# A change to a kernel

A Trainium2 kernel in raw Bass. Each change is traced through the code before it is run; then its result is given, and at the end why.

## The kernel

This version passes the check below. Parts that the changes do not touch are left out, as marked.

~~~python
from contextlib import ExitStack
import numpy as np
import concourse.bass as bass
from concourse import mybir
F32 = mybir.dt.float32
BF16 = mybir.dt.bfloat16
I32 = mybir.dt.int32
U32 = mybir.dt.uint32
F32R = mybir.dt.float32r
ACT = mybir.ActivationFunctionType
ALU = mybir.AluOpType
AX = mybir.AxisListType
B, T, D = 2, 2048, 256
NTOK = B * T
P = 128
KT = D // P
CH = 512
TPC = CH // P
NCH = NTOK // CH
CPS = T // CH
NT = NTOK // P
H0, DH = 16, 16
HG = 4
NS = B * H0 // HG
JT = T // P
VW = 32
SPLIT = 3
Q_PARTS = (0, 0, 1, 1, 0, 2)
K_PARTS = (0, 1, 0, 1, 2, 0)
QROWS = DH * len(Q_PARTS)
EPS = 1e-5
MASKED = -1e30
# ... lines 33 to 37 left out
ST = 512
SPT = ST // P
# ... lines 40 to 46 left out
REGION = NTOK + ST
NSLOT = E1 * REGION + ST
ZW = SPT * D
# ... lines 50 to 53 left out
    def __init__(self, engine, sem, start=0):
        self.engine, self.sem, self.start, self.n = engine, sem, start, 0
    def add(self, instruction):
        instruction.then_inc(self.sem, 1)
        self.n += 1
# ... lines 59 to 63 left out
def first(i):
    return isinstance(i, int) and i == 0
def at(i, step, n):
    return slice(i * step, i * step + n) if isinstance(i, int) else bass.ds(i * step, n)
class Mem:
    of_stage, cleared = [], []
    def __init__(self, nc, stack):
        self.nc, self.stack = nc, stack
    def sb(self, name, shape, dt=F32):
        return self.stack.enter_context(self.nc.sbuf_tensor(name, shape, dt))
    def ps(self, name, shape, dt=F32):
        return self.stack.enter_context(self.nc.psum_tensor(name, shape, dt))
    def sem(self, name):
        taken = self.nc.alloc_semaphore(name)
        Mem.of_stage.append(taken)
        return taken
SA, CA, GA, SB_, CB, GB = range(6)
def modulation(nc, a, k):
    with ExitStack() as stack:
        m = Mem(nc, stack)
        wm = m.sb("wm", [P, 2, KT, 6 * D])
        cT = m.sb("cT", [P, 2, KT, B])
# ... lines 86 to 92 stand in the diff
        product, copied, own = m.sem("mod_product"), m.sem("mod_copied"), m.sem("mod_own")
        x_loaded = [m.sem(f"x_loaded{b}") for b in range(B)]
        LOADS = 6
        with nc.Block() as block:
            @block.gpsimd
            def _(pool):
                for b in range(B):
                    pool.dma_start(k.x[:, b * JT:(b + 1) * JT, :],
                                   a["x"][b * T:(b + 1) * T, :].rearrange("(t p) d -> p t d", p=P)).then_inc(x_loaded[b], 16)
            @block.sync
            def _(sp):
                sp.dma_start(cT[:, 0, :, :], a["cT0"]).then_inc(loaded, 16)
                sp.dma_start(cT[:, 1, :, :], a["cT1"]).then_inc(loaded, 16)
# ... lines 106 to 112 stand in the diff
                act.wait_ge(loaded, 16 * LOADS)
                nc.scalar.activation(silu_c[:, :, :, :], cT[:, :, :, :], ACT.Silu).then_inc(c_ready, 1)
                n = 0
                for layer in range(2):
                    for b in range(B):
                        for half in range(3):
                            act.wait_ge(product, n + 1)
                            nc.scalar.activation(
                                k.mods[layer][:, b, 2 * half:2 * half + 2, :],
                                pm[:, n % 2, :].rearrange("p (s d) -> p s d", s=2), ACT.Copy).then_inc(copied, 1)
# ... lines 123 to 140 left out
            def _(dve):
                nc.vector.memset(ones[:, :], 1.0).then_inc(ones_set, 1)
                dve.wait_ge(ones_set, 1)
# ... lines 144 to 149 left out
                for b in range(B):
                    dve.wait_ge(x_loaded[b], 16)
                    with dve.Fori(b * JT, (b + 1) * JT) as t:
                        nc.vector.bn_stats(out=k.stats[:, at(t, 1, 1), :].rearrange("p o s -> p (o s)"),
                                           in_=k.x[:, at(t, 1, 1), :].rearrange("p o d -> p (o d)"))
# ... lines 155 to 161 stand in the diff
                        own_n.add(nc.vector.tensor_scalar(mods[:, :, which, :], mods[:, :, which, :], 1.0, None, ALU.add))
def guard_gates(nc, k, own, sign, mag):
    for mods in k.mods:
        for which in (GA, GB):
            gate = mods[:, :, which, :]
# ... lines 167 to 205 left out
def projections(nc, a, k):
    with ExitStack() as stack:
# ... lines 208 to 222 left out
        h_ready, turned, hT_high, hT_ready = m.sem("a_h_ready"), m.sem("a_turned"), m.sem("a_hT_high"), m.sem("a_hT_ready")
# ... lines 224 to 228 left out
        own, ones_set = m.sem("a_own"), m.sem("a_ones_set")
# ... lines 230 to 241 left out
        with nc.Block() as block:
# ... lines 243 to 267 left out
                def add(i, qk):
                    pool.wait_ge(qk_taken, 4 * i + 2 * qk + 2)
                    if not first(i):
                        pool.wait_ge(last_part, 2 * i + qk - 1)
                    nc.gpsimd.tensor_tensor(rem[:, qk, :, :], rot[:, qk, 0, :, :], rot[:, qk, 1, :, :],
                                            ALU.add).then_inc(rot_ready, 1)
# ... lines 274 to 330 left out
            def _(act):
# ... lines 332 to 342 left out
                def split(i, qk):
                    act.wait_ge(rot_ready, 2 * i + qk + 1)
                    if not first(i):
                        act.wait_ge(parts_stored[qk], 16 * SPLIT * i)
                    nc.scalar.activation(parts[:, qk, 0, :, :], rem[:, qk, :, :], ACT.Copy).then_inc(rounded, 1)
                    act.wait_ge(rem_ready, 2 * i + qk + 1)
                    nc.scalar.activation(parts[:, qk, 1, :, :], rem[:, qk, :, :], ACT.Copy).then_inc(rounded, 1)
# ... lines 350 to 356 left out
                for cols in columns:
                    nc.scalar.activation(w[:, HI, :, cols], raw[:, :, cols], ACT.Copy).then_inc(w_high, 1)
# ... lines 359 to 361 left out
            def _(pe):
                def turn(i):
# ... lines 364 to 370 left out
                    last.then_inc(turned, 1)
# ... lines 372 to 403 left out
UNITS = sum(TPC * (c + 1) for c in range(CPS))
NBUF = 3
# ... lines 406 to 429 stand in the diff
        o_taken, o_turned, att_ready = m.sem("o_taken"), m.sem("o_turned"), m.sem("att_ready")
# ... lines 431 to 446 stand in the diff
        assert (NS - 2) % NBUF == 0
        def ends_chunk(u):
            c, i, bank, hp = max_units[u]
            return (i, bank, hp) == (TPC - 1, c, HG // 2 - 1)
        def all_stages(engine, stage):
            stage(0, 0, True, 1)
            with engine.Fori(0, (NS - 2) // NBUF) as turn:
# ... lines 454 to 468 stand in the diff
                    src = k.qk_scr[qk, part][at(s, HG * DH, HG * DH), columns].rearrange("(h d) t -> d h t", h=HG)
                    engine.dma_start(dst[DH * g:DH * (g + 1), s % NBUF, :, columns], src).then_inc(loaded, 16)
        def load_values(engine, s, loaded):
            engine.dma_start(va[:, s % NBUF, :, :], k.v_scr[s, :, :, :]).then_inc(loaded, 16)
# ... lines 473 to 492 stand in the diff
                    n = CPS * s + c
                    sp.wait_ge(max_rows_ready, n + 1)
                    sp.dma_start(k.max_scr[c % 2], max_rows[:, c % 2, :]).then_inc(max_stored, 16)
                    sp.wait_ge(max_stored, 16 * n + 16)
                    if not first(n):
                        sp.wait_ge(max_placed, 16 * n)
                    sp.dma_start(qa[QROWS:QROWS + SPLIT, buf, :, c * CH:(c + 1) * CH],
                                 k.max_scr[c % 2].rearrange("(o h) t -> o h t", o=SPLIT)).then_inc(max_placed, 16)
                def stage(s, buf, more, loads):
                    for n in range(UNITS):
                        turned = maxima_turned_at(s, n, more)
# ... lines 504 to 506 left out
                load_stage(sp, 0, slice(T // 2, T), stage0_rest_loaded)
                load_values(sp, 0, stage0_rest_loaded)
                for c in range(2):
                    place(0, 0, c)
# ... lines 511 to 671 stand in the diff
                    step = Count(dve, own, MAX_OWN * n)
                    dve.wait_ge(max_taken, NMAX * s + sum(ends_chunk(u) * (u + 1) for u in range(NMAX) if max_units[u][0] == c))
                    if not first(n):
                        dve.wait_ge(max_turned, n)
                    part = [max_parts[:, :, q, :].rearrange("p i h -> p h i") for q in range(SPLIT)]
                    step.step(nc.vector.tensor_reduce(out=row_max[:, :, :], in_=tile_max[:, :, :, 0:c + 1],
                                                      op=ALU.max, axis=AX.X))
                    step.step(nc.vector.tensor_scalar(part[0], row_max[:, :, :], -1.0, None, ALU.mult))
                    step.step(nc.vector.scalar_tensor_tensor(out=max_rest[:, :, :], in0=row_max[:, :, :], scalar=-1.0,
                                                             in1=part[0], op0=ALU.mult, op1=ALU.subtract))
# ... lines 682 to 692 stand in the diff
                        k.x[:, at(b * JT + c * TPC, 1, TPC), at(s % (H0 // HG), HG * DH, HG * DH)]
                        .rearrange("p u (h d) -> p u h d", h=HG),
                        o[:, :, :, 0:DH], recip[:, :, :].unsqueeze(3).to_broadcast([P, TPC, HG, DH]),
# ... lines 696 to 720 stand in the diff
        w = m.sb("wo", [P, KT, D])
        xin = m.sb("o_xin", [P, 2, TPC, D])
# ... lines 723 to 726 left out
        p_o = m.ps("o_po", [P, TPC, D])
        w_loaded, still_ready = m.sem("o_w_loaded"), m.sem("o_still_ready")
        x_loaded = [m.sem(f"o_x_loaded{n}") for n in range(2)]
        turned, aT_ready, product = m.sem("o_turned_"), m.sem("o_aT_ready"), m.sem("o_product")
        scaled, x1_ready = m.sem("o_scaled"), m.sem("o_x1_ready")
        with nc.Block() as block:
            @block.sync
            def _(sp):
                def load(i, par):
                    sp.dma_start(xin[:, par, :, :],
                                 a["x"][at(i, CH, CH), :].rearrange("(u p) d -> p u d", p=P)).then_inc(x_loaded[par], 16)
# ... lines 738 to 745 left out
            def _(act):
                def chunk(i):
                    if not first(i):
                        act.wait_ge(turned, i)
                    nc.scalar.activation(still[:, :, :], k.x[:, at(i, TPC, TPC), :], ACT.Copy).then_inc(still_ready, 1)
                    act.wait_ge(turned, i + 1)
                    if not first(i):
                        act.wait_ge(product, i)
                    nc.scalar.activation(aT[:, :, :], p_t[:, :, :], ACT.Copy).then_inc(aT_ready, 1)
# ... lines 755 to 758 left out
            def _(pe):
                def chunk(i):
# ... lines 761 to 765 left out
                    last.then_inc(turned, 1)
# ... lines 767 to 792 left out
def top1_experts(nc, a, k):
# ... lines 794 to 796 left out
    with ExitStack() as stack:
# ... lines 798 to 811 left out
        loaded = m.sem("c_loaded")
        w_high, w_ready = m.sem("c_w_high"), m.sem("c_w_ready")
        h_centered, h_scaled, h_ready = m.sem("c_h_centered"), m.sem("c_h_scaled"), m.sem("c_h_ready")
        turned, hT_high, hT_ready, gate_psum = m.sem("c_turned"), m.sem("c_hT_high"), m.sem("c_hT_ready"), m.sem("c_gate_psum")
        picked, onehot_ready, expert_psum = m.sem("c_picked"), m.sem("c_onehot_ready"), m.sem("c_expert_psum")
# ... lines 817 to 822 stand in the diff
            tile(1, 1, 2)
            with engine.Fori(1, NT // 2 - 1) as i:
# ... lines 825 to 830 left out
        with nc.Block() as block:
            @block.sync
            def _(sp):
                sp.dma_start(raw_gate[:, :, :], a["gateT"].rearrange("(k p) n -> p k n", p=P)).then_inc(loaded, 16)
# ... lines 835 to 840 stand in the diff
                    pool.wait_ge(h_centered, t + 1)
# ... lines 842 to 870 left out
            def _(act):
                def round_hT(t, par):
                    act.wait_ge(turned, t + 1)
                    nc.scalar.activation(hT[:, par, HI, :, :], p_t[:, :, :], ACT.Copy).then_inc(hT_high, 1)
                def tile(t, par, more):
# ... lines 876 to 880 left out
                    for e in range(HALF, E0):
                        act.wait_ge(expert_psum, BANKS * t + e // EPB + 1)
                        nc.scalar.activation(terms[:, e - HALF, :], p_e[:, e // EPB, (e % EPB) * D:(e % EPB + 1) * D],
                                             ACT.Copy, scale=onehot[:, par, e:e + 1]).then_inc(taken_act, 1)
                act.wait_ge(loaded, 16 * LOADS)
                nc.scalar.activation(gate[:, HI, :, :], raw_gate[:, :, :], ACT.Copy).then_inc(w_high, 1)
                for bank in range(BANKS):
                    nc.scalar.activation(bank_of(w, HI, bank), raw[:, :, bank * CH:(bank + 1) * CH], ACT.Copy).then_inc(w_high, 1)
# ... lines 889 to 891 left out
            def _(pe):
                def turn(t, par):
# ... lines 894 to 898 left out
                    last.then_inc(turned, 1)
# ... lines 900 to 910 left out
                def experts(t, par, bank):
                    if first(t):
                        pe.wait_ge(w_ready, bank + 2)
                    elif bank < BANKS // 2:
                        pe.wait_ge(taken_dve, HALF * (t - 1) + EPB * (bank + 1))
                    else:
                        pe.wait_ge(taken_act, HALF * (t - 1) + EPB * (bank - BANKS // 2 + 1))
# ... lines 918 to 930 left out
            def _(dve):
# ... lines 932 to 960 left out
                def tile(t, par, more):
# ... lines 962 to 971 left out
                    if more:
                        rest_of_hT(t + 1, 1 - par)
                    if not first(t):
# ... lines 975 to 980 stand in the diff
                center(1, 1)
# ... lines 982 to 985 left out
def layer1(nc, a, k):
    with ExitStack() as stack:
# ... lines 988 to 994 left out
        iota, later, ones = m.sb("r_iota", [P, E1]), m.sb("r_later", [P, P]), m.sb("r_ones", [P, P])
# ... lines 996 to 1021 left out
        count, nhalf, both = m.sb("r_count", [P, E1]), m.sb("r_nhalf", [P, E1]), m.sb("r_both", [P, 2, E1])
        ends, start = m.sb("r_ends", [P, 2, 2, E1]), m.sb("r_start", [P, 2, E1])
        base, tail_f = m.sb("r_base", [P, 2, E1]), m.sb("r_tail_f", [P, E1])
# ... lines 1025 to 1028 left out
        zeros = u_sb[:, 0, 0, :]
# ... lines 1030 to 1032 left out
        p_o = m.ps("d_po", [P, TPC, D])
# ... lines 1034 to 1043 left out
        turned, copied = m.sem("l_turned"), m.sem("l_copied")
# ... lines 1045 to 1067 left out
        with nc.Block() as block:
# ... lines 1069 to 1092 left out
            def _(pool):
# ... lines 1094 to 1096 left out
                def bias_rows(j):
# ... lines 1098 to 1100 left out
                    rows = h[:, j // B % 2, j % B, :, :]
# ... lines 1102 to 1247 left out
            def _(pe):
# ... lines 1249 to 1280 left out
                def scores(j):
                    if j == 0:
                        pe.wait_ge(small_loaded, 16 * SMALL_LOADS)
                    pe.wait_ge(copied, turn_no[2, j] + 1)
                    if j >= B:
                        pe.wait_ge(ranked, j // B)
                    for u in range(TPC):
                        for kt in range(KT):
                            last = nc.tensor.matmul(p_l[:, j % 2, u, :], zT[:, j % 2, kt, u * P:(u + 1) * P],
                                                    w_l[:, kt, :], start=kt == 0, stop=kt == KT - 1)
                    last.then_inc(logit_psum, 1)
# ... lines 1292 to 1333 left out
            def _(dve):
# ... lines 1335 to 1370 left out
                def weigh(j):
# ... lines 1372 to 1374 left out
                    rows = xn_all[:, rows_of(j), :]
# ... lines 1376 to 1400 left out
                def residual(c, n):
                    j = B * c + n
                    hh, x = h[:, c % 2, n, :, :], k.x[:, rows_of(j), :]
# ... lines 1404 to 1413 left out
                def spread(j):
                    rows = rows_of(j)
# ... lines 1416 to 1576 left out
def routed_experts(nc, a, k):
    with ExitStack() as stack:
# ... lines 1579 to 1595 left out
        turned, xT_high, xT_ready = m.sem("f_turned"), m.sem("f_xT_high"), m.sem("f_xT_ready")
# ... lines 1597 to 1606 left out
        def piece(q, one, two):
            which, n = pieces[q]
# ... lines 1609 to 1617 left out
        with nc.Block() as block:
            @block.sync
            def _(sp):
                def load(t):
                    size, par = SIZES[t], t % 2
                    if t:
                        sp.wait_ge(turned, t)
                    row = sp.value_load(k.rows[0:1, t:t + 1], min_val=0, max_val=NSLOT - ST)
                    sp.dma_start(x[:, 0:size // P, :], k.x_slots[bass.ds(row, size), :].rearrange("(u p) d -> p u d", p=P)
                                 ).then_inc(x_loaded, 16)
                    if t >= 2:
                        sp.wait_ge(w1_ready, PIECES1 * (t - 1))
                        sp.wait_ge(w2_ready, PIECES2 * (t - 1))
                    e = sp.value_load(k.owners[0:1, t:t + 1], min_val=0, max_val=E1 - 1)
                    for ab, src in enumerate((a["W1a"], a["W1b"])):
                        sp.dma_start(raw1[:, par, ab * KT:(ab + 1) * KT, :],
                                     src[bass.ds(e, 1), :, :].rearrange("o (k p) f -> p (o k) f", p=P)
                                     ).then_inc(w1_loaded[par], 16)
                    sp.dma_start(raw2[:, par, :, :], a["W2"][bass.ds(e, 1), :, :].rearrange("o (k p) d -> p (o k) d", p=P)
                                 ).then_inc(w2_loaded[par], 16)
                    if t >= 2:
                        sp.wait_ge(y_ready, t - 1)
                    sp.dma_start(b1[:, par, :], a["b1"][bass.ds(e, 1), :, :].rearrange("o p f -> (o p) f")
                                 ).then_inc(b_loaded[par], 16)
                    sp.dma_start(b2[:, par, :], a["b2"][bass.ds(e, 1), :].rearrange("o d -> (o d)").partition_broadcast(P)
                                 ).then_inc(b_loaded[par], 16)
# ... lines 1644 to 1851 left out
                    sp.wait_ge(stored[par], 16 * (NCH // 2))
class Kept:
# ... lines 1854 to 1860 stand in the diff
        self.spread, self.neghalf = m.sb("spread", [P, NT]), m.sb("neghalf", [P, NT])
# ... lines 1862 to 1867 left out
        self.owners, self.rows = m.sb("owners", [P, NTILES], I32), m.sb("rows", [P, NTILES], I32)
# ... lines 1869 to 1873 left out
        self.x_slots, self.y_slots = dram("x_slots", [NSLOT, D]), dram("y_slots", [NSLOT, D])
# ... lines 1875 to 1882 left out
    for sem in Mem.of_stage:
        nc.sync.sem_clear(sem)
    for sem in Mem.cleared:
# ... lines 1886 to 1910 left out
def lay_out(inputs):
# ... lines 1912 to 1940 left out
    table = np.concatenate([lin, np.multiply(lin, HT), experts * REGION, experts, experts])
    a["tile_table"] = np.tile(table.astype(np.float32), (P, 1))
    theta = np.power(np.float32(10000.0), np.float32(-2.0) * np.arange(DH // 2, dtype=np.float32) / np.float32(DH))
    angle = (np.arange(T, dtype=np.float32)[:, None] * theta[None, :]).T.repeat(2, axis=0)
# ... lines 1945 to 1952 stand in the diff
    from concourse.bass_utils import run_bass_kernel_spmd
# ... lines 1954 to 1961 left out
~~~

## The check

Each version is built for the chip and then run in the instruction-level simulator with its race detector on. The run must end, and the outputs must be finite and agree with the reference within bounds. A version can fail by a data race, a semaphore race, a deadlock, NaN or inf, wrong values, a read of memory that it has not written, or a refusal by the build. The simulator fills memory that was never written with NaN and refuses most reads of bytes that still belong to an earlier tile.

## Change 1, to the kernel above

~~~diff
--- before.py
+++ after.py
@@ -86,7 +86,7 @@
         silu_c = m.sb("silu_c", [P, 2, KT, B])
         ones = m.sb("mod_ones", [P, P])
         cb = m.sb("cb", [P, 2, KT, B, P])
-        masks = m.sb("masks_f32", [P, 2, P])
+        masks = m.sb("masks_f32", [P, P])
         pm = m.ps("pmod", [P, 2, 2 * D])
         loaded = k.constants_loaded
         c_ready, cb_ready, ones_set = m.sem("silu_c_ready"), m.sem("cb_ready"), m.sem("mod_ones_set")
@@ -106,7 +106,7 @@
                 for layer, name in enumerate(("wmod0", "wmod1")):
                     sp.dma_start(wm[:, layer, :, :], a[name].rearrange("(k p) n -> p k n", p=P)).then_inc(loaded, 16)
                 sp.dma_start(k.ident[:, :], a["ident"]).then_inc(loaded, 16)
-                sp.dma_start(masks[:, :, :], a["masks"]).then_inc(loaded, 16)
+                sp.dma_start(masks[:, :], a["masks"]).then_inc(loaded, 16)
                 sp.wait_ge(loaded, 16 * LOADS)
             @block.scalar
             def _(act):
@@ -155,7 +155,7 @@
                 dve.wait_ge(loaded, 16 * LOADS)
                 own_n = Count(dve, own)
                 own_n.add(nc.vector.tensor_copy(k.identb[:, :], k.ident[:, :]))
-                own_n.add(nc.vector.tensor_copy(k.masks[:, :, :], masks[:, :, :]))
+                own_n.add(nc.vector.tensor_copy(k.masks[:, :], masks[:, :]))
                 dve.wait_ge(copied, 6 * B)
                 for mods in k.mods:
                     for which in (CA, CB):
@@ -406,24 +406,25 @@
 def attention(nc, a, k):
     with ExitStack() as stack:
         m = Mem(nc, stack)
+        NPROBS, NSCORES = 3, 3
         qa = m.sb("qa", [P, NBUF, HG, T], BF16)
         ka = m.sb("ka", [P, NBUF, HG, T], BF16)
         va = m.sb("va3", [P, NBUF, JT, HG * VW])
-        probs = m.sb("probs", [P, 2, HG, CH])
+        probs = m.sb("probs", [P, NPROBS, HG, CH])
         tile_max = m.sb("tile_max", [P, HG, TPC, CPS])
         row_max = m.sb("row_max", [P, HG, TPC])
         max_rest = m.sb("max_rest", [P, HG, TPC])
         max_parts = m.sb("max_parts", [P, TPC, SPLIT, HG], BF16)
         max_rows = m.sb("max_rows", [SPLIT * HG, 2, CH], BF16)
-        o_sb = m.sb("o_sb", [P, 2, CH])
+        o_sb = m.sb("o_sb", [P, CH])
         recip = m.sb("recip", [P, TPC, HG])
-        p_s = m.ps("p_s", [P, 2, CH])
+        p_s = m.ps("p_s", [P, NSCORES, CH])
         p_m = m.ps("p_m", [P, 2, 2, CH])
         p_o = m.ps("p_o", [P, CH])
-        p_misc = m.ps("p_misc", [P, CH])
         stage_loaded, stage0_loaded = [m.sem(f"stage_loaded{n}") for n in range(NBUF)], m.sem("stage0_loaded")
         stage0_rest_loaded = m.sem("stage0_rest_loaded")
         scores_ready, probs_ready, probs_used = m.sem("scores_ready"), m.sem("probs_ready"), m.sem("probs_used")
+        diag_masked = m.sem("diag_masked")
         max_scores, max_taken = m.sem("max_scores"), m.sem("max_taken")
         max_parts_ready, max_turned, max_rows_ready = m.sem("max_parts_ready"), m.sem("max_turned"), m.sem("max_rows_ready")
         max_stored, max_placed = m.sem("max_stored"), m.sem("max_placed")
@@ -431,16 +432,24 @@
         ones_set, own, recip_ready = m.sem("ones_set"), m.sem("b_own"), m.sem("recip_ready")
         sign, mag = (probs[:, 0, n, :].rearrange("p (b d) -> p b d", b=B) for n in range(2))
         gates_own = m.sem("b_gates_own")
-        zeros, zeros_set, slots_zeroed = m.sb("zeros", [P, ZW]), m.sem("zeros_set"), m.sem("slots_zeroed")
         LOADS = 2 * len(Q_PARTS) + 1
         NMAX = 2 * UNITS
         MAX_OWN = 4
-        ZEROS = -(-(NSLOT // ST) // (NS - 1))
         units = [(c, j) for c in range(CPS) for j in range(TPC * (c + 1))]
         max_units = [(c, i, bank, hp) for c in range(CPS) for i in range(TPC) for bank in range(c + 1)
                      for hp in range(HG // 2)]
         assert len(max_units) == NMAX == 2 * len(units)
+        diag_no = {}
+        for n, (c, j) in enumerate(units):
+            if j >= TPC * c:
+                diag_no[n] = len(diag_no)
+        DIAGS = len(diag_no)
         MAX_LEAD = 22
+        MAXIMA = [(2, 1), (1, 0), (1, 0), (1, 0), (2, 1), (1, 2), (2, 1), (1, 0), (2, 0), (2, 0),
+                  (2, 0), (1, 1), (1, 0), (2, 0), (2, 1), (1, 0), (2, 1), (1, 1), (1, 1), (2, 0),
+                  (2, 1), (1, 0), (1, 0), (1, 1), (2, 1), (1, 1), (1, 1), (1, 0), (1, 0), (2, 1),
+                  (1, 0), (2, 1), (1, 2), (2, 1), (1, 0), (2, 1), (1, 1), (1, 1), (1, 1), (1, 0)]
+        assert sum(map(sum, MAXIMA)) == NMAX
         TURN_MAXIMA = {5: (2, False), 19: (3, False), 23: (0, True), 31: (1, True)}
         AFTER_O, AFTER_TURN_O = 0, 3
         assert UNITS - MAX_LEAD == 18 and AFTER_TURN_O == TPC - 1
@@ -454,15 +463,66 @@
                 for n in range(1, NBUF + 1):
                     stage(NBUF * turn + n, n % NBUF, True, turn + (n + 1) // NBUF + ((n + 1) % NBUF > 0))
             stage(NS - 1, (NS - 1) % NBUF, False, 0)
-        def max_unit(s, n, more):
-            if n + MAX_LEAD < UNITS:
-                return s, n + MAX_LEAD
-            return (s + 1, n + MAX_LEAD - UNITS) if more else None
+        def maxima_of(n, pair, more):
+            u0 = 2 * MAX_LEAD + sum(map(sum, MAXIMA[:n])) + (MAXIMA[n][0] if pair else 0)
+            return [u for u in range(u0, u0 + MAXIMA[n][pair]) if u < NMAX or more]
         def maxima_turned_at(s, n, more):
             c, following = TURN_MAXIMA.get(n, (None, False))
             if c is None or following and not more:
                 return None
             return (s + 1 if following else s), c
+        def output_at(s, n):
+            c, j = units[n]
+            if j != AFTER_TURN_O or not c and first(s):
+                return None
+            return (s, c - 1) if c else (s - 1, CPS - 1)
+        M_ORDER, S_ORDER = [], []
+        for n, (c, j) in enumerate(units):
+            M_ORDER += [("max", u) for pair in range(2) for u in maxima_of(n, pair, True)]
+            S_ORDER += [("exp", HG * n + h) for h in range(HG)]
+            if n in TURN_MAXIMA:
+                S_ORDER.append(("rows", CPS * TURN_MAXIMA[n][1] + TURN_MAXIMA[n][0]))
+            if j == AFTER_TURN_O:
+                M_ORDER.append(("out", c - 1))
+        M_AT, S_AT = {x: i for i, x in enumerate(M_ORDER)}, {x: i for i, x in enumerate(S_ORDER)}
+        assert len(M_ORDER) % 2 == 0
+        def m_bank(x):
+            return M_AT[x] % 2
+        def s_bank(x, buf):
+            return (M_SHIFT * buf + S_AT[x]) % NSCORES
+        M_SHIFT = len(S_ORDER) % NSCORES
+        def wait_m_bank(pe, s, x, more):
+            i = M_AT[x] - 2
+            if i < 0:
+                what, which = M_ORDER[i]
+                which -= NMAX if what == "max" else CPS
+                if first(s):
+                    what, which = "max", 2 * MAX_LEAD + i
+            else:
+                what, which = M_ORDER[i]
+            if first(s) and (what, which) == ("out", -1):
+                what, which = M_ORDER[i - 2]
+            if not more and what == "max" and which >= NMAX:
+                while what == "max" and which >= NMAX:
+                    i -= 2
+                    what, which = M_ORDER[i]
+            if what == "max":
+                pe.wait_ge(max_taken, NMAX * s + which + 1)
+            else:
+                pe.wait_ge(att_ready, CPS * s + which + 2)
+        def wait_s_bank(pe, s, x, more):
+            i = S_AT[x] - NSCORES
+            if i < 0 and first(s):
+                if i + NSCORES < 2:
+                    pe.wait_ge(max_rows_ready, i + NSCORES + 1)
+                return
+            if not more and S_ORDER[i][0] == "rows" and S_ORDER[i][1] >= CPS:
+                i -= NSCORES
+            what, which = S_ORDER[i]
+            if what == "rows":
+                pe.wait_ge(max_rows_ready, CPS * (s if i >= 0 else s - 1) + which + 1)
+            else:
+                pe.wait_ge(probs_ready, HG * UNITS * s + which + 1 - (0 if i >= 0 else HG * UNITS))
         def load_stage(engine, s, columns, loaded):
             for g, (qp, kp) in enumerate(zip(Q_PARTS, K_PARTS)):
                 for dst, qk, part in ((qa, 0, qp), (ka, 1, kp)):
@@ -473,20 +533,29 @@
         with nc.Block() as block:
             @block.gpsimd
             def _(pool):
-                nc.gpsimd.memset(ka[QROWS:QROWS + SPLIT, :, :, :], 1.0).then_inc(ones_set, 1)
-                for s in range(1, NS):
-                    if s == 1:
-                        pool.wait_ge(stage0_rest_loaded, 16 * LOADS)
+                def load(s):
                     if s >= NBUF:
                         pool.wait_ge(probs_used, UNITS * (s - NBUF + 1))
                     load_stage(pool, s, slice(0, T), stage_loaded[s % NBUF])
                     load_values(pool, s, stage_loaded[s % NBUF])
-                    if s == 1:
-                        pool.wait_ge(zeros_set, 1)
-                    for t in range((s - 1) * ZEROS, min(s * ZEROS, NSLOT // ST)):
-                        pool.dma_start(k.y_slots[t * ST:(t + 1) * ST, :].rearrange("(p u) d -> p (u d)", p=P), zeros[:, :]
-                                       ).then_inc(slots_zeroed, 16)
-                pool.wait_ge(slots_zeroed, 16 * (NSLOT // ST))
+                def mask(s, n):
+                    c, j = units[n]
+                    lo = (j - TPC * c) * P
+                    for h in range(HG):
+                        pool.wait_ge(probs_ready, HG * (UNITS * s + n) + h + 1)
+                        block_ = probs[:, (UNITS * s + n) % NPROBS, h, lo:lo + P]
+                        last = nc.gpsimd.affine_select(block_, block_, pattern=[[1, P]], compare_op=ALU.is_ge, fill=0.0, base=0,
+                                                       channel_multiplier=-1)
+                    last.then_inc(diag_masked, 1)
+                nc.gpsimd.memset(ka[QROWS:QROWS + SPLIT, :, :, :], 1.0).then_inc(ones_set, 1)
+                pool.wait_ge(stage0_rest_loaded, 16 * LOADS)
+                for s in range(1, NBUF):
+                    load(s)
+                for s in range(NS):
+                    for n in diag_no:
+                        mask(s, n)
+                    if s + NBUF < NS:
+                        load(s + NBUF)
             @block.sync
             def _(sp):
                 def place(s, buf, c):
@@ -511,161 +580,142 @@
                 all_stages(sp, stage)
             @block.tensor
             def _(pe):
-                def maximum(s, buf, u):
+                def maximum(s, buf, u, at_bank):
                     c, i, bank, hp = max_units[u]
                     width = CH if bank < c else P * (i + 1)
-                    if u >= 2 or not first(s):
-                        pe.wait_ge(max_taken, NMAX * s + u - 1)
                     for hh in range(2):
                         hd = 2 * hp + hh
                         q0 = (c * TPC + i) * P
-                        last = nc.tensor.matmul(p_m[:, u % 2, hh, 0:width], qa[0:QROWS, buf, hd, q0:q0 + P],
+                        last = nc.tensor.matmul(p_m[:, at_bank, hh, 0:width], qa[0:QROWS, buf, hd, q0:q0 + P],
                                                 ka[0:QROWS, buf, hd, bank * CH:bank * CH + width],
                                                 start=True, stop=bank < c)
                         if bank == c:
-                            last = nc.tensor.matmul(p_m[:, u % 2, hh, width - P:width], k.identb[:, :],
-                                                    k.masks[:, 0, :], start=False, stop=True)
+                            last = nc.tensor.matmul(p_m[:, at_bank, hh, width - P:width], k.identb[:, :],
+                                                    k.masks[:, :], start=False, stop=True)
                     last.then_inc(max_scores, 1)
-                def scores(s, buf, n, h):
+                def scores(s, buf, n, h, more):
                     c, j = units[n]
                     lo = max(0, j - TPC * c) * P
-                    if HG * n + h >= 2 or not first(s):
-                        pe.wait_ge(probs_ready, HG * (UNITS * s + n) + h - 1)
-                    last = nc.tensor.matmul(p_s[:, h % 2, lo:CH], ka[0:QROWS + SPLIT, buf, h, j * P:(j + 1) * P],
-                                            qa[0:QROWS + SPLIT, buf, h, c * CH + lo:(c + 1) * CH],
-                                            start=True, stop=j < TPC * c)
-                    if j >= TPC * c:
-                        last = nc.tensor.matmul(p_s[:, h % 2, lo:lo + P], k.identb[:, :], k.masks[:, 1, :],
-                                                start=False, stop=True)
-                    last.then_inc(scores_ready, 1)
+                    x = ("exp", HG * n + h)
+                    wait_s_bank(pe, s, x, more)
+                    nc.tensor.matmul(p_s[:, s_bank(x, buf), lo:CH], ka[0:QROWS + SPLIT, buf, h, j * P:(j + 1) * P],
+                                     qa[0:QROWS + SPLIT, buf, h, c * CH + lo:(c + 1) * CH],
+                                     start=True, stop=True).then_inc(scores_ready, 1)
                 def values(s, buf, n):
                     c, j = units[n]
                     lo = max(0, j - TPC * c) * P
-                    pe.wait_ge(probs_ready, HG * (UNITS * s + n) + HG)
+                    if n in diag_no:
+                        pe.wait_ge(diag_masked, DIAGS * s + diag_no[n] + 1)
+                    else:
+                        pe.wait_ge(probs_ready, HG * (UNITS * s + n) + HG)
                     if j == 0 and (c or not first(s)):
                         pe.wait_ge(o_taken, CPS * s + c)
                     for h in range(HG):
                         last = nc.tensor.matmul(p_o[VW * h:VW * (h + 1), lo:CH], va[:, buf, j, VW * h:VW * (h + 1)],
-                                                probs[:, n % 2, h, lo:CH], start=j == 0, stop=j == TPC * (c + 1) - 1)
+                                                probs[:, (buf * UNITS + n) % NPROBS, h, lo:CH], start=j == 0, stop=j == TPC * (c + 1) - 1)
                     last.then_inc(probs_used, 1)
-                def turn_maxima(n):
+                def turn_maxima(n, at_bank):
                     pe.wait_ge(max_parts_ready, n + 1)
-                    rows = p_misc[:, :].bitcast(BF16)
+                    rows = p_s[:, at_bank, :].bitcast(BF16)
                     for i in range(TPC):
                         last = nc.tensor.transpose(rows[0:SPLIT * HG, i * P:(i + 1) * P],
                                                    max_parts[:, i, :, :].rearrange("p s h -> p (s h)"), k.identb[:, :])
                     last.then_inc(max_turned, 1)
-                def turn_outputs(n, parity):
-                    pe.wait_ge(o_taken, n + 1)
+                def turn_outputs(s, c, at_bank):
+                    pe.wait_ge(o_taken, CPS * s + c + 1)
                     for u in range(TPC):
-                        last = nc.tensor.transpose(p_misc[:, u * P:(u + 1) * P], o_sb[:, parity, u * P:(u + 1) * P],
+                        last = nc.tensor.transpose(p_m[:, at_bank, 0, u * P:(u + 1) * P], o_sb[:, u * P:(u + 1) * P],
                                                    k.ident[:, :])
                     last.then_inc(o_turned, 1)
-                def turn_m(s, c):
-                    if c == 2 and not first(s):
-                        pe.wait_ge(att_ready, CPS * s + 1)
-                    elif c == 0:
-                        pe.wait_ge(max_rows_ready, CPS * s)
-                    elif c == 2:
-                        pe.wait_ge(max_rows_ready, 2)
-                    elif c == 3:
-                        pe.wait_ge(att_ready, CPS * s + 3)
-                    else:
-                        pe.wait_ge(att_ready, CPS * s)
-                    turn_maxima(CPS * s + c)
-                def turn_o(s, c, more):
-                    if c == 1:
-                        pe.wait_ge(att_ready, CPS * s + 2)
-                    elif c == 0:
-                        pe.wait_ge(max_rows_ready, CPS * s + 3)
-                    elif c == 2:
-                        pe.wait_ge(max_rows_ready, CPS * s + (5 if more else 4))
-                    else:
-                        pe.wait_ge(max_rows_ready, CPS * s + (6 if more else 4))
-                        if not more:
-                            pe.wait_ge(att_ready, CPS * s + 4)
-                    turn_outputs(CPS * s + c, c % 2)
                 def stage(s, buf, more, loads):
                     nbuf = (buf + 1) % NBUF
                     for n, (c, j) in enumerate(units):
                         if j == 0:
                             pe.wait_ge(max_placed, 16 * (CPS * s + c + 1))
-                        for h in range(HG):
-                            scores(s, buf, n, h)
-                            if h == 1:
+                        for pair in range(2):
+                            scores(s, buf, n, 2 * pair, more)
+                            scores(s, buf, n, 2 * pair + 1, more)
+                            if pair:
                                 if n:
                                     values(s, buf, n - 1)
                                 elif not first(s):
                                     values(s - 1, (buf - 1) % NBUF, UNITS - 1)
-                        w = max_unit(s, n, more)
-                        if w:
-                            own_stage = n + MAX_LEAD < UNITS
-                            if w[1] == 0:
-                                pe.wait_ge(stage_loaded[nbuf], 16 * LOADS * loads)
-                            for u in (2 * w[1], 2 * w[1] + 1):
-                                maximum(w[0], buf if own_stage else nbuf, u)
+                            for u in maxima_of(n, pair, more):
+                                if u == NMAX:
+                                    pe.wait_ge(stage_loaded[nbuf], 16 * LOADS * loads)
+                                wait_m_bank(pe, s, ("max", u), more)
+                                if u < NMAX:
+                                    maximum(s, buf, u, m_bank(("max", u)))
+                                else:
+                                    maximum(s + 1, nbuf, u - NMAX, m_bank(("max", u)))
                         turned = maxima_turned_at(s, n, more)
                         if turned:
-                            turn_m(*turned)
-                        if j == AFTER_TURN_O and c:
-                            turn_o(s, c - 1, more)
-                        elif j == AFTER_TURN_O and not first(s):
-                            turn_o(s - 1, CPS - 1, True)
+                            x = ("rows", CPS * TURN_MAXIMA[n][1] + TURN_MAXIMA[n][0])
+                            wait_s_bank(pe, s, x, more)
+                            turn_maxima(CPS * turned[0] + turned[1], s_bank(x, buf))
+                        out = output_at(s, n)
+                        if out:
+                            x = ("out", c - 1)
+                            wait_m_bank(pe, s, x, more)
+                            turn_outputs(*out, m_bank(x))
                 pe.wait_ge(stage0_loaded, 16 * (LOADS - 1))
                 for u in range(2 * MAX_LEAD):
                     if max_units[u][:3] == (CPS // 2, 0, 0) and u % 2 == 0:
                         pe.wait_ge(stage0_rest_loaded, 16 * LOADS)
-                    maximum(0, 0, u)
+                    if u >= 2:
+                        pe.wait_ge(max_taken, u - 1)
+                    maximum(0, 0, u, u % 2)
                     if ends_chunk(u):
-                        c = max_units[u][0]
-                        if c:
-                            pe.wait_ge(max_rows_ready, c)
-                        turn_maxima(c)
+                        turn_maxima(max_units[u][0], max_units[u][0])
                 pe.wait_ge(ones_set, 1)
                 all_stages(pe, stage)
                 values(NS - 1, (NS - 1) % NBUF, UNITS - 1)
-                turn_o(NS - 1, CPS - 1, False)
+                pe.wait_ge(att_ready, CPS * NS)
+                pe.wait_ge(max_taken, NMAX * NS)
+                turn_outputs(NS - 1, CPS - 1, 0)
             @block.scalar
             def _(act):
-                def exponentials(s, n):
+                def exponentials(s, buf, n):
                     c, j = units[n]
                     lo = max(0, j - TPC * c) * P
-                    if n >= 2 or not first(s):
-                        act.wait_ge(probs_used, UNITS * s + n - 1)
+                    if n >= NPROBS or not first(s):
+                        act.wait_ge(probs_used, UNITS * s + n - NPROBS + 1)
                     for h in range(HG):
                         act.wait_ge(scores_ready, HG * (UNITS * s + n) + h + 1)
-                        nc.scalar.activation(probs[:, n % 2, h, lo:CH], p_s[:, h % 2, lo:CH], ACT.Exp,
+                        nc.scalar.activation(probs[:, (buf * UNITS + n) % NPROBS, h, lo:CH],
+                                             p_s[:, s_bank(("exp", HG * n + h), buf), lo:CH], ACT.Exp,
                                              scale=DH ** -0.5).then_inc(probs_ready, 1)
                 def take_o(s, c, n_last):
                     act.wait_ge(probs_used, UNITS * s + n_last + 1)
-                    nc.scalar.activation(o_sb[:, c % 2, :], p_o[:, :], ACT.Copy).then_inc(o_taken, 1)
-                def take_rows(n, c):
+                    nc.scalar.activation(o_sb[:, :], p_o[:, :], ACT.Copy).then_inc(o_taken, 1)
+                def take_rows(n, c, at_bank):
                     act.wait_ge(max_turned, n + 1)
                     if not (isinstance(n, int) and n < 2):
                         act.wait_ge(max_stored, 16 * (n - 1))
-                    nc.scalar.activation(max_rows[:, c % 2, :], p_misc[:, :].bitcast(BF16)[0:SPLIT * HG, 0:CH],
+                    nc.scalar.activation(max_rows[:, c % 2, :], p_s[:, at_bank, :].bitcast(BF16)[0:SPLIT * HG, 0:CH],
                                          ACT.Copy).then_inc(max_rows_ready, 1)
                 def stage(s, buf, more, loads):
                     for n, (c, j) in enumerate(units):
-                        exponentials(s, n)
+                        exponentials(s, buf, n)
                         if j == AFTER_O and c:
                             take_o(s, c - 1, n - 1)
                         elif j == AFTER_O and not first(s):
                             take_o(s - 1, CPS - 1, UNITS - 1)
-                        turned = maxima_turned_at(s, n - 1, more)
+                        turned = maxima_turned_at(s, n, more)
                         if turned:
-                            take_rows(CPS * turned[0] + turned[1], turned[1])
+                            at_bank = s_bank(("rows", CPS * TURN_MAXIMA[n][1] + TURN_MAXIMA[n][0]), buf)
+                            take_rows(CPS * turned[0] + turned[1], turned[1], at_bank)
                 for c in range(2):
-                    take_rows(c, c)
+                    take_rows(c, c, c)
                 all_stages(act, stage)
                 take_o(NS - 1, CPS - 1, UNITS - 1)
             @block.vector
             def _(dve):
-                def take_max(s, u):
+                def take_max(s, u, at_bank):
                     c, i, bank, hp = max_units[u]
                     width = CH if bank < c else P * (i + 1)
                     dve.wait_ge(max_scores, NMAX * s + u + 1)
-                    nc.vector.tensor_reduce(out=tile_max[:, 2 * hp:2 * hp + 2, i, bank], in_=p_m[:, u % 2, :, 0:width],
+                    nc.vector.tensor_reduce(out=tile_max[:, 2 * hp:2 * hp + 2, i, bank], in_=p_m[:, at_bank, :, 0:width],
                                             op=ALU.max, axis=AX.X).then_inc(max_taken, 1)
                 def split_max(s, c):
                     n = CPS * s + c
@@ -682,11 +732,11 @@
                     step.step(nc.vector.tensor_copy(part[1], max_rest[:, :, :]))
                     nc.vector.tensor_tensor(part[2], max_rest[:, :, :], part[1], ALU.subtract).then_inc(max_parts_ready, 1)
                     assert step.n == MAX_OWN
-                def divide(s, c):
+                def divide(s, c, at_bank):
                     n = CPS * s + c
                     b = s // (H0 // HG)
                     dve.wait_ge(o_turned, n + 1)
-                    o = p_misc[:, :].rearrange("p (u h w) -> p u h w", u=TPC, h=HG)
+                    o = p_m[:, at_bank, 0, :].rearrange("p (u h w) -> p u h w", u=TPC, h=HG)
                     nc.vector.reciprocal(recip[:, :, :], o[:, :, :, DH]).then_inc(recip_ready, 1)
                     dve.wait_ge(recip_ready, n + 1)
                     nc.vector.tensor_tensor(
@@ -696,25 +746,23 @@
                         ALU.mult).then_inc(att_ready, 1)
                 def stage(s, buf, more, loads):
                     for n, (c, j) in enumerate(units):
-                        w = max_unit(s, n, more)
-                        if w:
-                            for u in (2 * w[1], 2 * w[1] + 1):
-                                take_max(w[0], u)
-                                if ends_chunk(u):
-                                    split_max(w[0], max_units[u][0])
-                        if j == AFTER_TURN_O and c:
-                            divide(s, c - 1)
-                        elif j == AFTER_TURN_O and not first(s):
-                            divide(s - 1, CPS - 1)
-                nc.vector.memset(zeros[:, :], 0.0).then_inc(zeros_set, 1)
+                        for pair in range(2):
+                            for u in maxima_of(n, pair, more):
+                                of, v = (s, u) if u < NMAX else (s + 1, u - NMAX)
+                                take_max(of, v, m_bank(("max", u)))
+                                if ends_chunk(v):
+                                    split_max(of, max_units[v][0])
+                        out = output_at(s, n)
+                        if out:
+                            divide(*out, m_bank(("out", c - 1)))
                 nc.vector.memset(recip[:, :, :], 0.0).then_inc(att_ready, 1)
                 guard_gates(nc, k, Count(dve, gates_own), sign, mag)
                 for u in range(2 * MAX_LEAD):
-                    take_max(0, u)
+                    take_max(0, u, u % 2)
                     if ends_chunk(u):
                         split_max(0, max_units[u][0])
                 all_stages(dve, stage)
-                divide(NS - 1, CPS - 1)
+                divide(NS - 1, CPS - 1, 0)
 def output_projection(nc, a, k):
     with ExitStack() as stack:
         m = Mem(nc, stack)
@@ -817,6 +865,7 @@
         taken_dve, taken_act = m.sem("c_taken_dve"), m.sem("c_taken_act")
         paired, half_ready, summed = m.sem("c_paired"), m.sem("c_half_ready"), m.sem("c_summed")
         own = m.sem("c_own")
+        zeros, zeros_set, slots_zeroed = m.sb("zeros", [P, ZW]), m.sem("zeros_set"), m.sem("slots_zeroed")
         LOADS, PICKS = 3, 3
         def all_tiles(engine, tile):
             tile(0, 0, 2)
@@ -835,6 +884,11 @@
                 sp.dma_start(iota[:, :], a["iota8"]).then_inc(loaded, 16)
                 sp.dma_start(raw[:, :, :], a["expertT"].rearrange("(k p) n -> p k n", p=P)).then_inc(loaded, 16)
                 sp.wait_ge(loaded, 16 * LOADS)
+                sp.wait_ge(zeros_set, 1)
+                with sp.Fori(0, NSLOT // ST) as t:
+                    sp.dma_start(k.y_slots[at(t, ST, ST), :].rearrange("(p u) d -> p (u d)", p=P), zeros[:, :]
+                                 ).then_inc(slots_zeroed, 16)
+                sp.wait_ge(slots_zeroed, 16 * (NSLOT // ST))
             @block.gpsimd
             def _(pool):
                 def scale(t, par):
@@ -975,6 +1029,7 @@
                         finish(t - 1, 1 - par)
                     if more:
                         pick(t + 1, 1 - par)
+                nc.vector.memset(zeros[:, :], 0.0).then_inc(zeros_set, 1)
                 aggregate(nc, Count(dve, own), k).then_inc(k.ve_ready, 1)
                 dve.wait_ge(k.rstd_ready, 2)
                 center(0, 0)
@@ -1854,7 +1909,7 @@
     def __init__(self, nc, m):
         self.ident = m.sb("ident", [P, P])
         self.identb = m.sb("identb", [P, P], BF16)
-        self.masks = m.sb("masks", [P, 2, P], BF16)
+        self.masks = m.sb("masks", [P, P], BF16)
         self.mods = [None, m.sb("mods1", [P, B, 6, D])]
         self.stats = m.sb("stats", [P, NT, 6])
         self.mean, self.ve, self.rstd = m.sb("mean", [P, NT]), m.sb("ve", [P, NT]), m.sb("rstd", [P, NT])
@@ -1945,8 +2000,7 @@
     sign = np.where(np.arange(DH) % 2 == 0, -1, 1).astype(np.float32)[:, None]
     a["trig"] = np.stack([np.tile(np.cos(angle), (P // DH, 1)), np.tile(sign * np.sin(angle), (P // DH, 1))], axis=1)
     a["ident"] = np.eye(P, dtype=np.float32)
-    later = np.triu(np.full((P, P), MASKED, np.float32), 1)
-    a["masks"] = np.stack([later, later.T], axis=1)
+    a["masks"] = np.triu(np.full((P, P), MASKED, np.float32), 1)
     return {n: np.ascontiguousarray(v) for n, v in a.items()}
 def kernel(**inputs):
     import concourse.bacc as bacc
~~~

### Trace

**1. The diff in order.**
- `masks` and `k.masks` shrink to [P, P]; one load and one copy follow them.
- Attention: `probs` gets 3 slots, `o_sb` 1, `p_s` 3 banks; `p_misc` goes; `diag_masked` is new; `zeros` leaves.
- New schedules: `MAXIMA`, `M_ORDER`, `S_ORDER`, `wait_m_bank`, `wait_s_bank`, `output_at`.
- Pool: loads rearranged, `mask` added, zeroing DMAs removed.
- PE, Act and DVE: bank arguments; `turn_m` and `turn_o` replaced.
- `top1_experts`: `zeros`, its memset and a loop of zeroing DMAs on `sp`.
- `lay_out`: one mask.

**2. Constants and space.** CPS = 4, TPC = 4, UNITS = 40, NS = 8, NMAX = 80. The rows of `MAXIMA` sum to 20, 20, 19 and 21, total 80, so the assert holds. `M_ORDER` has 80 + 4 = 84 entries (even). `S_ORDER` has 160 + 4 = 164, and 164 % 3 = 2 = `M_SHIFT`. PSUM: 3 + 4 + 1 = 8 banks.
SBUF in attention, in bytes per partition: qa 49152, ka 49152, va 24576, probs 24576, tile_max 256, row_max and max_rest 128, max_parts 96, max_rows 2048, o_sb 2048, recip 64: 152096. Kept data: ident 512, identb 256, masks 256, two mods 24576, x 32768, stats 768, mean/ve/rstd 384, spread/neghalf 256, giving 211872. The Trainium skill's SBUF page gives about 208 KiB usable, 212992 bytes. About 1.1 KB remains for `owners`, `rows` and fields in left-out lines. The change adds 8192 - 2048 - 4096 - 256 = 1792 bytes here. The total cannot be completed, so this remains a risk.

**3. Mask meaning.** `maximum` adds `k.masks[:, :]` = triu(…, 1) on [query, key], so later keys are masked, as part 0 did. In `probs`, the partition is the key and the column the query. `affine_select` with pattern step 1 and multiplier -1 keeps column - partition >= 0, so query >= key survives. Pool touches SBUF only. Could Exp overflow on the unmasked triangle? It needs (score - max)/4 above 88; normalised inputs make that improbable.

**4. Probs slots.** The slot is (buf*40 + n) % 3. Since 40 % 3 = 1 and buf = s % 3, it equals Pool's (40s + n) % 3. Act waits `probs_used` >= 40s + n - 2, meaning the values of three units back are done. Stage 0 n=3 waits 1; stage 1 n=0 waits 38, unit 37 of stage 0, same slot. Does Pool's write get covered? `values` waits `diag_masked` >= 16s + diag_no + 1 before incrementing `probs_used`, and Pool waited on all four heads' `probs_ready`. The four selects precede one increment on `last`; each Q7 core takes its shares in sequence and completion needs all eight, so `last` covers the others.

**5. Score banks.** Index 164s + S_AT modulo 3 matches `(2*buf + S_AT) % 3`. At stage 0, exps 0 and 1 use banks 0 and 1, where the prefix put rows 0 and 1; the waits are `max_rows_ready` 1 and 2. Bank 2 is unused before exp 2. Exp index 3 waits `probs_ready` 1. At stage 1 index 0, i = -3 is exp 157, giving 160 + 157 + 1 - 160 = 158, correct. Rows at units 5, 19, 23, 31 carry numbers 2, 3, 4, 5, and `CPS*s + which + 1` counts them. In the last stage, skipped rows 4 and 5 step back by 3 to an exp in the same bank. Act now takes rows at the same unit as PE turns them, after that unit's exps, in `S_ORDER` order.

**6. Maximum banks.** The prefix uses u % 2 through 43; u=44 has index 0. Its wait: i = -2 is max 122, minus 80 gives 42, so `max_taken` >= 80s + 43. `("out", -1)` sits at index 6 (after 44..49), bank 0, and waits on max 48. Index 8 is max 51: it waits `att_ready` >= 4s + 1. The memset gives 1 and divide n raises it to n + 2, so divide(s-1, 3) gives 4s + 1. In stage 0 it falls back to index 4, max 48. Outputs 0, 1, 2 come at units 7, 15, 27. In the last stage, the walk back over maxima >= 80 reaches an existing user of that parity. The final turn waits `att_ready` 32 and `max_taken` 640, both exactly reached, then uses bank 0, as does `divide(NS - 1, CPS - 1, 0)`.

**7. Split and turn order.** Chunk 2 ends (u=47) at unit 1 and is turned at 5; chunk 3 ends (79) at 17 and is turned at 19. The next stage's chunk 0 (87) ends at 21, turned at 23; chunk 1 (103) at 30, turned at 31. Each `split_max` waits `max_turned` n, raised by an earlier PE turn, so no cycle arises. u=80 falls at unit 18, where PE waits `stage_loaded[nbuf]`, before any next-stage maximum.

**8. One `o_sb`.** Does `take_o(c)` overwrite before `turn_outputs(c-1)` has read? That turn is issued at j == 3 of chunk c. `take_o(c)` waits `probs_used` for the chunk's last unit. In the tightest case, chunk 0, values(3) is issued in unit 4, after the turn at unit 3. Matmuls complete in program order on TensorE, as the Trainium skill's tensor engine page states, so the wait covers the reads. `p_o` reuse retains `o_taken`.

**9. Deadlock.** PE unit n needs exps of at least three positions back; those need values(n-3), issued in unit n-2. Act's `take_o` needs values(n-1), issued in unit n after scores(n,3), which needs exp (n,0), already before `take_o`. Pool's `load(s+3)` waits 40(s+1), met by values(s,39) in stage s+1 unit 0, whose mask Pool has already done. Stage 3's load is needed only at stage 2 unit 18. A buffer's qa, ka and va are free once its last values are done, since its maxima and scores precede them on PE.

**10. Guard scratch.** `sign, mag` lie in probs slot 0, written by DVE. Exp of unit 0 depends on `max_placed`, through rows and `max_parts_ready`, raised by DVE after `guard_gates`. The chain holds.

**11. Moved zeroing.** DVE sets `zeros` before `zeros_set`; `sp` waits for it, issues 73 DMAs if E1 = 8, and waits the full 16 * (NSLOT // ST). The loop covers `t` 0 to NSLOT//ST - 1. The users of y slots come later. `top1_experts` space cannot be summed; growth is 4 KiB.

**12. Weighing.** No fault was found. The riskiest new access is the Pool write into `probs`, closed by `pe.wait_ge(diag_masked, DIAGS * s + diag_no[n] + 1)`. The residual risk is the tight attention SBUF total. The version is expected to pass.

Verdict before the run: it passes the check (chance of passing: 80 in 100).

### Result

The version passed the check. It also gave the right result on a Trainium2 chip.

## Why change 1 passed

A near version failed with a data race:

~~~text
PsumBankConflict: PSUM bank conflict (core 0): PE WRITE(p_m) and the earlier DVE READ(p_m) both use PSUM bank 5, partitions 0-31, and nothing orders them: the earlier instruction is DVE instruction #200 and engine PE is only synchronized with DVE instructions through #199.
Prior Instruction I-12871 : DVE TensorReduce wait:S[max_scores]>=19 out=[dt.float32@tile_max_set+9:[[64, 128], [16, 2]]] in=[dt.float32@p_m_set+1024:[[2048, 128], [512, 2], [1, 384]]] op=AluOpType.max axis=AxisListType.X  update:S[max_taken]++1
[cut]
~~~

From that version to this one (the hunks that bear on the fault; one other is left out):

~~~diff
--- before.py
+++ after.py
@@ -581,8 +581,7 @@
             @block.tensor
             def _(pe):
-                def maximum(s, buf, u):
+                def maximum(s, buf, u, at_bank):
                     c, i, bank, hp = max_units[u]
                     width = CH if bank < c else P * (i + 1)
-                    at_bank = m_bank(("max", u if u >= 2 * MAX_LEAD else u + NMAX))
                     for hh in range(2):
                         hd = 2 * hp + hh
@@ -647,7 +646,7 @@
                                 wait_m_bank(pe, s, ("max", u), more)
                                 if u < NMAX:
-                                    maximum(s, buf, u)
+                                    maximum(s, buf, u, m_bank(("max", u)))
                                 else:
-                                    maximum(s + 1, nbuf, u - NMAX)
+                                    maximum(s + 1, nbuf, u - NMAX, m_bank(("max", u)))
                         turned = maxima_turned_at(s, n, more)
                         if turned:
@@ -666,5 +665,5 @@
                     if u >= 2:
                         pe.wait_ge(max_taken, u - 1)
-                    maximum(0, 0, u)
+                    maximum(0, 0, u, u % 2)
                     if ends_chunk(u):
                         turn_maxima(max_units[u][0], max_units[u][0])
@@ -713,9 +712,8 @@
             @block.vector
             def _(dve):
-                def take_max(s, u):
+                def take_max(s, u, at_bank):
                     c, i, bank, hp = max_units[u]
                     width = CH if bank < c else P * (i + 1)
                     dve.wait_ge(max_scores, NMAX * s + u + 1)
-                    at_bank = m_bank(("max", u if u >= 2 * MAX_LEAD else u + NMAX))
                     nc.vector.tensor_reduce(out=tile_max[:, 2 * hp:2 * hp + 2, i, bank], in_=p_m[:, at_bank, :, 0:width],
                                             op=ALU.max, axis=AX.X).then_inc(max_taken, 1)
@@ -752,5 +750,5 @@
                             for u in maxima_of(n, pair, more):
                                 of, v = (s, u) if u < NMAX else (s + 1, u - NMAX)
-                                take_max(of, v)
+                                take_max(of, v, m_bank(("max", u)))
                                 if ends_chunk(v):
                                     split_max(of, max_units[v][0])
@@ -761,5 +759,5 @@
                 guard_gates(nc, k, Count(dve, gates_own), sign, mag)
                 for u in range(2 * MAX_LEAD):
-                    take_max(0, u)
+                    take_max(0, u, u % 2)
                     if ends_chunk(u):
                         split_max(0, max_units[u][0])
~~~

The easiest place to break was the handover between `maximum` and `take_max` on the two banks of `p_m`. In a stage, turned outputs share those banks. `M_ORDER` places ("max", 98), ("out", 2), ("max", 99) at indices 57, 58, 59, so maxima 98 and 99 both use bank 1. `wait_m_bank` follows that order. The prefix issues no outputs and waits `pe.wait_ge(max_taken, u - 1)`, which protects a bank only if banks strictly alternate. `maximum(0, 0, u, u % 2)` and `take_max(0, u, u % 2)` supply that alternation.

The near version took the prefix bank from `m_bank` of `u + NMAX`. There u=18 and u=19 map to 98 and 99, both bank 1. Maximum 19 waited only for `max_taken` >= 18, which u=17 satisfies, while the reduce of u=18 could still be reading. The message names exactly that reader: `wait:S[max_scores]>=19`, offset 1024 (bank 1 of `p_m`), width 384, with PE synchronized one DVE instruction short. That the PE write is maximum 19 is likely, since it is not named. The near version on a chip: not run.

The trace in hindsight. The forecast was right. Step 6 decided it: "The prefix uses u % 2 through 43", then `max_taken` >= 80s + 43 at u=44 and `att_ready` >= 4s + 1 at index 8, all of which recount. It did not write out why u % 2 suits the prefix wait of u - 1. Step 2's sum of 211872 bytes includes a second mods tensor whose allocation is left out, while `owners` and `rows` have a width `NTILES` whose value is not printed and the remaining Kept fields are left out; the pass settles that the space fits. Step 3's doubt about Exp on the unmasked triangle rested on a guess about input sizes; it is settled for the tested inputs only.

To carry over. When a bank number comes from a schedule table that interleaves several users, check that each wait counts back to the previous user of the same bank, and check separately any prologue that runs only some of those users.
